# A change to a kernel

A Trainium2 kernel in raw Bass for eight cores. Each change is traced through the code before it is run; then its result is given, and at the end why.

## The inputs

From the reference program:

~~~python
kernel_name = 'mk_decoder_postln_d2_seqx_r8_44b737'
~~~

The reference program's inputs, by name, type and shape, before any split over the cores:

~~~text
x: float32 [32, 64, 256]
ctx_1024: float32 [32, 64, 128]
mask_BxS2_bf1: bool [32, 64]
L0_attn_Wq: float32 [256, 256]
L0_attn_Wk: float32 [16, 256]
L0_attn_Wv: float32 [16, 256]
L0_attn_Wo: float32 [256, 256]
L0_xattn_Wq: float32 [256, 2048]
L0_xattn_Wk: float32 [128, 2048]
L0_xattn_Wv: float32 [128, 2048]
L0_xattn_Wo: float32 [2048, 256]
L0_xattn_gq: float32 [128]
L0_xattn_gk: float32 [128]
L0_ffn_w_gate: int8 [256, 1024]
L0_ffn_w_up: int8 [256, 1024]
L0_ffn_w_down: int8 [1024, 256]
L0_ffn_s_gate: float32 [1024]
L0_ffn_s_up: float32 [1024]
L0_ffn_s_down: float32 [256]
L1_attn_Wq_c: float32 [256, 64]
L1_attn_Wq_up: float32 [64, 2048]
L1_attn_Wk: float32 [256, 128]
L1_attn_Wv: float32 [256, 128]
L1_attn_W_comp: float32 [4096, 128]
L1_attn_q_norm_w: float32 [128]
L1_attn_k_norm_w: float32 [128]
L1_attn_sink: float32 [16]
L1_attn_Wg: float32 [4, 512, 256]
L1_attn_Wo: float32 [1024, 256]
L1_xattn_Wq: float32 [256, 2048]
L1_xattn_Wk: float32 [128, 1024]
L1_xattn_Wv: float32 [128, 1024]
L1_xattn_Wo: float32 [2048, 256]
L1_ffn_wq_gate: int32 [704, 256]
L1_ffn_s_gate: float32 [704]
L1_ffn_wq_up: int32 [704, 256]
L1_ffn_s_up: float32 [704]
L1_ffn_wq_down: int32 [256, 704]
L1_ffn_s_down: float32 [256]
~~~

## The kernel

This version passes the check below. Parts that the changes do not touch are left out, as marked.

~~~python
from contextlib import ExitStack
import concourse.bass as bass
from concourse import mybir
F32 = mybir.dt.float32
BF16 = mybir.dt.bfloat16
F32R = mybir.dt.float32r
I32 = mybir.dt.int32
I8 = mybir.dt.int8
U8 = mybir.dt.uint8
ALU = mybir.AluOpType
ACT = mybir.ActivationFunctionType
AX = mybir.AxisListType
NCORES = 8
P = 128
B, T, D = 32, 64, 256
CB = B // NCORES
CN = CB * T
NT = CN // P
KD = D // P
H, HD = 16, 128
NP = H // 2
NU = H // 4
KV = 8
NB = 4
W1 = T + NB
# ... lines 26 to 31 left out
KEY_BANK = {("kt0", 2): 4, ("kt0", 3): 5, ("kt0", 6): 4, ("kt0", 7): 5}
def step_order():
    both = (0, 1)
    turned0, valued0 = (lambda p: [("vt0", p)] if p < NP else []), (lambda p: [("v0", p, j) for j in both])
    early = [("k0", i) for i in range(8)] + turned0(0) + turned0(1)
    for p in range(NP - 1):
        early += valued0(p) + turned0(p + 2)
    early += [("kt0", 0), ("kt0", 1)] + valued0(NP - 1)
# ... lines 40 to 51 stand in the diff
STEPS, STEP_AT = step_order()
LAST_V1 = {b: max((n for n in STEPS if n[0] == "v1" and STEP_AT[n][1] == b), key=STEPS.index) for b in (0, 1, 7)}
class Order:
    def __init__(self, eng, sem):
        self.eng, self.sem, self.n = eng, sem, 0
    def count(self, ins):
        ins.then_inc(self.sem, 1)
        self.n += 1
        return self.n
    def then(self, ins):
        self.eng.wait_ge(self.sem, self.count(ins))
def build(nc, a, out):
    ctx = ExitStack()
    step_no = {name: n for name, (n, _, _) in STEP_AT.items()}
    with ctx:
        def sb(name, shape, dt=F32):
            return ctx.enter_context(nc.sbuf_tensor(name, shape, dt))
        def sem(name):
            return ctx.enter_context(nc.semaphore(name))
# ... lines 71 to 74 left out
        def view(region, at, *shape):
# ... lines 76 to 78 left out
            v = region[:, at:at + n]
# ... lines 80 to 93 left out
        early = sb("early", [P, 456])
        late = sb("late", [P, 828])
        Y = sb("Y", [P, NT, D])
        VT = sb("VT", [P, 2, 2 * CN])
        Eflat = sb("E", [P, 2 * 8 * W1])
# ... lines 99 to 104 left out
        ones = sb("ones", [P, P])
# ... lines 106 to 117 left out
        cb = sb("cb", [P, 2, 8, NB + 1])
# ... lines 119 to 124 left out
        eps5, eps6, eps6b, minus128 = (eps[:, i:i + 1] for i in range(4))
        ps = ctx.enter_context(nc.psum_tensor("ps", [P, 8, 512], F32))
        XT, a0k_w, a0v_w = view(first, 0, KD, CN), view(first, 512, KD, P), view(first, 768, KD, 16)
        ident, causal, headmask, ctxT = view(early, 0, P), view(early, P, T), view(early, 192, 8), view(early, 200, CN)
        keep, blockmask, cols = view(late, 0, T), view(late, 64, NB), view(late, 68, 40)
        cos1, sin1, turn1 = view(late, 108, T), view(late, 172, T)[0:64], view(late, 236, T)
        sd0, sd1, sinkB = view(late, 300, D), view(late, 556, D), view(late, 812, H)
        HI, LO = view(HLr, 0, 1024), view(HLr, 1024, 1024)
        gq_c, gk_c, gqk_c = cols[:, 0:1], cols[:, 1:2], cols[:, 2:3]
        qw_c, kw_c, qkw_c = cols[:, 3:4], cols[:, 4:5], cols[:, 5:6]
# ... lines 135 to 137 left out
        x1v_w, x1o_w, x1k_w, up_w = view(S1, 0, KV, HD), view(S1, 1024, H, D), view(S1, 5120, KV, HD), view(S1, 6144, NU, 4, P)
        f1_f32, f1_tail = view(S1, 0, 4096), view(S1, 4096, D)
# ... lines 140 to 153 left out
        qcT, keysT, vals = view(S7, 0, CN), view(S7, 256, CB, W1), view(S7, 528, CB, HD)
        l1t1, l1t2, l1k = (view(S7, 1040 + CN * j, CN) for j in range(3))
        rotA, rotB = view(S7, 1808, 2, 2 * CN), view(S7, 2832, 2, 2 * CN)
        keysS = view(S7, 5136, CB, W1)
        x1q_hi = view(S7r, 1040, KD, H * HD)
        ckv, ckt, kwB = view(S7, 3856, HD)[0:16], view(S7, 3984, HD)[0:16], view(S7, 4112, HD)[0:16]
        cq_w, k1_w, v1_w = view(small, 0, KD, 64), view(small, 128, KD, HD), view(small, 384, KD, HD)
        raw0 = view(HL, 0, 1536).bitcast(I32)
# ... lines 162 to 170 left out
        E = Eflat[:].rearrange("p (r g k) -> p r g k", r=2, k=W1)
        ksq = view(S4, 0, 8, 512)
        x_hi, x_lo = (r[:, 0:KD * CN].rearrange("p (k n) -> p k n", k=KD) for r in (HI, LO))
        f1_raw = [f1_f32[:, 1408 * j:1408 * (j + 1)].rearrange("p (k n) -> p k n", n=FF1N) for j in range(2)]
        f1_parts = ((f1g, f1_raw[0], slice(0, P), (slice(None), slice(0, FF1N))),
                    (f1u, f1_raw[1], slice(0, P), (slice(None), slice(0, FF1N))),
                    (f1d, f1_f32[:, 2816:4096].rearrange("p (j n) -> p j n", n=D), slice(0, P), (slice(0, 5), slice(None))),
                    (f1d, f1_tail[0:64], slice(0, 64), (5, slice(None))))
        h_hi, h_lo = (r[:, KD * CN:2 * KD * CN].rearrange("p (k n) -> p k n", k=2) for r in (HI, LO))
        (d_x, d_first, d_early, d_a0, d_a0o, d_xv, d_xq, d_const, d_f0, d_l1, d_l1o, d_up, d_comp, d_x1, d_kw, d_x1q, d_f1, d_ck, d_out) = (
            sem("d_" + n) for n in ("x", "first", "early", "a0", "a0o", "xv", "xq", "const", "f0", "l1", "l1o", "up", "comp", "x1", "kw",
                                    "x1q", "f1", "ck", "out"))
# ... lines 183 to 189 stand in the diff
            sem("a0_" + n) for n in ("w", "qmm", "kmm", "vmm", "q", "k", "vbd", "kbd"))
        k_sq, k_red, k_ln, k_rs, k_norm = (sem("k_" + n) for n in ("sq", "red", "ln", "rs", "norm"))
        q_sq, q_sum, r_ln, r_row, r_T, r_rq = (sem(n) for n in ("q_sq", "q_sum", "r_ln", "r_row", "r_T", "r_rq"))
        rope_done, plain_done, rot_read = sem("rope_done"), sem("plain_done"), sem("rot_read")
        f0_cvt, f1_cvt, f1_hi, f1_int = (sem(n) for n in ("f0_cvt", "f1_cvt", "f1_hi", "f1_int"))
        q1_whi, q1_wlo, q1_xhi, q1_xlo = (sem("q1_" + n) for n in ("whi", "wlo", "xhi", "xlo"))
# ... lines 196 to 203 stand in the diff
        def unit(n, *more):
            U = Unit()
            U.s_done, U.s_free, U.exp, U.p_ready, U.t_done, U.pt_ready, U.o_done = (
                sem(f"{n}_{w}") for w in ("s_done", "s_free", "exp", "p_ready", "t_done", "pt_ready", "o_done"))
            return U, [sem(f"{n}_{w}") for w in more]
        U0, (U0.v_done, U0.ot_v) = unit("sa0", "v_done", "ot_v")
        U1, (U1.z_ready,) = unit("xa0", "z_ready")
# ... lines 211 to 216 left out
        def bank(i, n=512):
            return ps[:, i, 0:n]
        def step_bank(*step):
            return STEP_AT[step][1]
        def wait_copied(eng, *step):
            _, b, use = STEP_AT[step]
            eng.wait_ge(step_free[b], use)
# ... lines 224 to 226 left out
        def _(sp):
# ... lines 228 to 230 left out
            load(early[:], a["early"], d_early)
# ... lines 232 to 239 left out
            load(late[:], a["late"], d_const)
# ... lines 241 to 244 left out
            sp.wait_ge(step_mm, step_no["v0", NP - 1, 1] + 1)
# ... lines 246 to 249 left out
            sp.wait_ge(step_mm, step_no["q0", NP - 1] + 1)
# ... lines 251 to 255 left out
            sp.wait_ge(l_ckv, 1)
            for b in range(CB):
                sp.dma_start(vals[T:W1, b, :], ckv[NB * b:NB * b + NB, :]).then_inc(d_ck, 16)
            sp.wait_ge(step_mm, step_no["v1", NP - 1, 1] + 1)
            raw1 = f1_f32.bitcast(I32)
            load(raw1, a["f1"], d_f1)
            load(f1_tail[0:64].bitcast(I32), a["f1_tail"], d_f1)
# ... lines 263 to 268 left out
        def _(g):
            order = Order(g, g_own)
            g.memset(ones[:], 1.0).then_inc(const_g, 1)
# ... lines 272 to 281 left out
            for b in range(CB):
                g.tensor_tensor(kbd[:, b, :].rearrange("p (h k) -> p h k", k=T),
                                k0T[:, b * T:(b + 1) * T].unsqueeze(1).broadcast_to([P, 8, T]),
                                headmask.unsqueeze(2).broadcast_to([P, 8, T]), ALU.mult).then_inc(a0_kbd, 1)
            for i in range(8):
# ... lines 287 to 289 left out
                g.tensor_tensor(ksq[:, i, :], raw, raw, ALU.mult).then_inc(k_sq, 1)
# ... lines 291 to 295 left out
            for i in range(8):
                t, q = i % 2, i // 2
                raw = kraw[:, t, 4 * q:4 * q + 4, :]
                g.tensor_tensor(raw, raw, krs0[:, t, 4 * q:4 * q + 4].unsqueeze(2).broadcast_to([P, 4, HD]),
                                ALU.mult).then_inc(k_norm, 1)
# ... lines 301 to 304 left out
            for n, (w, src, p, at) in enumerate(f1_parts):
                g.wait_ge(f1_hi, n + 1)
                lo, hi = w[1][(p,) + at], w[0][(p,) + at].bitcast(F32)
# ... lines 308 to 315 left out
            for w in f1g + f1u:
                g.tensor_scalar(w[:, :, FF1N:FF1P], ones[:].rearrange("p (k n) -> p k n", k=KD), 0.0, None, ALU.mult).then_inc(f1_cvt, 1)
        @block.tensor
        def _(pe):
            mm = pe.matmul
            issued = []
            def step(*name):
                n = len(issued)
                assert STEPS[n] == name, (STEPS[n], name)
                issued.append(name)
                _, b, use = STEP_AT[name]
                if use >= 2:
                    pe.wait_ge(step_free[b], use - 1)
                return b
            def transposes(L):
                for t in range(NT):
                    pe.wait_ge(ln_done, NT * (L - 1) + t + 1)
                    for k in range(KD):
                        last = pe.transpose(ps[:, 7, k * CN + t * P:k * CN + (t + 1) * P], X[:, t, k * P:(k + 1) * P], ident)
                last.then_inc(xt_psum, 1)
            def cross_keys0(i):
                t, q = i % 2, i // 2
                b = step("k0", i)
# ... lines 339 to 342 left out
                mm(bank(b), ctxT[:, t * P:(t + 1) * P], xk_w[:, q * 512:(q + 1) * 512], start=True, stop=True).then_inc(step_mm, 1)
            def cross_keysT0(i):
                b = step("kt0", i)
                pe.wait_ge(k_norm, 2 * (i // 2) + 2)
                for l in range(2):
                    for t in range(NT):
                        last = pe.transpose(ps[:, b, l * CN + t * P:l * CN + (t + 1) * P], kraw[:, t, 2 * i + l, :], ident)
                last.then_inc(step_mm, 1)
            def values_turned(vt, slot, kv_w):
                b = step(vt, slot)
                for l in range(2):
                    last = mm(ps[:, b, l * CN:(l + 1) * CN], kv_w[:, 2 * slot + l, :], ctxT, start=True, stop=True, skip_group_check=True)
                last.then_inc(step_mm, 1)
            def values_out(vo, p, half, o_w, slot, shared):
                b = step(vo, p, half)
                wait_copied(pe, "vt" + vo[1], slot)
                for j in range(2):
                    for l in range(2):
                        s = 2 * half + j
                        x = VT[:, slot % 2, (p % 2 if shared else l) * CN + s * T:(p % 2 if shared else l) * CN + (s + 1) * T]
                        last = mm(ps[64 * l:64 * l + 64, b, j * D:(j + 1) * D], x, o_w[:, 2 * p + l, :], start=True, stop=True,
                                  skip_group_check=True)
                last.then_inc(step_mm, 1)
# ... lines 366 to 370 left out
            def values0(p):
                if p % 4 == 0:
                    pe.wait_ge(d_xo[p // 4], 16)
                for half in range(2):
                    values_out("v0", p, half, xo_w, p, False)
                turned0(p + 2)
            def turned1(gr):
                if gr == 0:
                    pe.wait_ge(d_x1, 16)
                values_turned("vt1", gr, x1v_w)
            def values1_pair(p):
                for half in range(2):
                    values_out("v1", p, half, x1o_w, p // 2, True)
            def keys1(i):
                b = step("k1", i)
                for l in range(2):
                    last = mm(ps[:, b, l * CN:(l + 1) * CN], x1k_w[:, 2 * i + l, :], ctxT, start=True, stop=True, skip_group_check=True)
                last.then_inc(step_mm, 1)
            def queries(name, i, w):
                b = step(name, i)
                for l in range(2):
                    h = 2 * i + l
                    for k in range(KD):
                        last = mm(ps[:, b, l * CN:(l + 1) * CN], w[:, k, h * HD:(h + 1) * HD], XT[:, k, :], start=k == 0, stop=k == 1,
                                  skip_group_check=True)
                last.then_inc(step_mm, 1)
# ... lines 397 to 403 left out
            def turned_sums(u):
                wait_copied(pe, "qr", u)
                wait_copied(pe, "qn", u)
                if u == 0:
                    pe.wait_ge(const_g, 7)
                    pe.wait_ge(y_read, 4)
                for i in range(2):
                    for a in range(2):
                        last = mm(ps[32 * a:32 * a + 32, scale_bank(2), 0:CN], picks[:, i, 3 - u:35 - u], SQ1[:, u % 2, i, a, :],
                                  start=u == 0 and i == 0, stop=u == NU - 1 and i == 1, skip_group_check=True)
                last.then_inc(q_sum, 1)
            def query_scales(n):
                m = (P, P, 64)[n]
                pe.wait_ge(r_row, n + 1)
                for t in range(NT):
                    last = pe.transpose(ps[:, scale_bank(n), t * P:t * P + m], rrows[n][0:m, t * P:(t + 1) * P], ident[0:m, 0:m])
                last.then_inc(r_T, 1)
            def score(U, u, b, w, keys, masked=False):
                if masked:
                    mm(bank(b), identb[:], vmaskb[:].rearrange("p q t l k -> p (q t l k)"), start=True, stop=False, skip_group_check=True)
                for q in range(2):
                    for t in range(NT):
                        for l in range(2):
                            h = 4 * u + 2 * q + l
                            for j in range(2):
# ... lines 429 to 431 left out
                                else:
                                    o = ps[64 * j:64 * j + 64, b + q, (t * 2 + l) * W1:(t * 2 + l + 1) * W1]
                                last = mm(o, qT[:, h, s * T:(s + 1) * T], keys(h, s), start=not masked, stop=True, skip_group_check=True)
                last.then_inc(U.s_done, 1)
            def turn_pairs(U, u):
                pe.wait_ge(U.p_ready, u + 1)
                for q in range(2):
                    for t in range(NT):
                        g = (q * NT + t) * 2
                        last = pe.transpose(ps[:, 2 + u % 2, (q * NT + t) * P:(q * NT + t + 1) * P],
                                            E64[:, u % 2, g:g + 2, :].rearrange("p l k -> p (l k)"), ident)
                last.then_inc(U.t_done, 1)
            def weigh_pairs(U, L, u):
# ... lines 445 to 447 left out
                for q in range(2):
                    for t in range(NT):
                        for j in range(2):
                            last = mm(ps[64 * j:64 * j + 64, 6, t * D:(t + 1) * D], PTx[:, u % 2, q, t, j * T:(j + 1) * T],
# ... lines 452 to 455 left out
            for k in range(KD):
                last = mm(ps[:, 2, 0:CN], a0k_w[:, k, :], XT[:, k, :], start=k == 0, stop=k == 1)
            last.then_inc(a0_kmm, 1)
            for b in range(CB):
                for j in range(2):
                    for k in range(KD):
                        last = mm(ps[64 * j:64 * j + 64, 3, b * 32 + 16 * j:b * 32 + 16 * j + 16], XT[:, k, b * T:(b + 1) * T],
                                  a0v_w[:, k, :], start=k == 0, stop=k == 1, skip_group_check=True)
            last.then_inc(a0_vmm, 1)
            def score0(u):
# ... lines 466 to 473 left out
                mm(bank(4 + u % 2), identb[:], causalb[:].rearrange("p h k -> p (h k)"), start=True, stop=False, skip_group_check=True)
                for j in range(2):
                    last = mm(ps[64 * j:64 * j + 64, 4 + u % 2, :], q0T[:, hf, t * P + 64 * j:t * P + 64 * j + 64], kbd[:, 2 * t + j, :],
# ... lines 477 to 481 left out
            for i in range(2):
                for k in range(KD):
                    last = mm(ps[:, 5, i * CN:(i + 1) * CN], a0q_w[:, k, i * P:(i + 1) * P], XT[:, k, :], start=k == 0, stop=k == 1,
# ... lines 485 to 495 left out
            for u in range(4):
                t, hf = divmod(u, 2)
                pe.wait_ge(U0.p_ready, u + 1)
                for m in range(4):
                    last = pe.transpose(ps[:, 3, m * P:(m + 1) * P], e0[:, u % 2, m * P:(m + 1) * P], ident)
# ... lines 501 to 505 left out
                for m in range(4):
                    for j in range(2):
                        last = mm(ps[32 * m:32 * m + 32, 2, j * T:(j + 1) * T], v0bd[:, 2 * t + j, :], PT0[:, m * P + j * T:m * P + (j + 1) * T],
# ... lines 509 to 518 left out
                last = mm(Yp[:, t, :], OT0[:, u % 2, :], a0o_w[:, hf, :], start=u == 0, stop=hf == 1, skip_group_check=True)
# ... lines 520 to 554 left out
            turned1(0)
            turned1(1)
# ... lines 557 to 560 left out
            values1_pair(0)
            values_out("v1", 1, 0, x1o_w, 0, True)
            transposes(2)
            values_out("v1", 1, 1, x1o_w, 0, True)
            def ffn(i, weights):
# ... lines 566 to 571 left out
                for j in range(nj + 2):
                    if j < nj:
                        if j >= 2:
                            pe.wait_ge(f_hid[i], j - 1)
                        for n, (w, x) in enumerate(gu):
                            if j == 0 and x is x_lo:
                                pe.wait_ge(f_xlo[i], 1)
                            for s in range(2):
                                for k in range(KD):
                                    last = mm(ps[:, 2 + 2 * s + j % 2, 0:CN], w[s][:, k, j * P:(j + 1) * P], x[:, k, :],
                                              start=n == 0 and k == 0, stop=n == len(gu) - 1 and k == 1, skip_group_check=True)
                        last.then_inc(f_mm[i], 1)
                    if j >= 2:
# ... lines 585 to 588 left out
                        for n, (h, w) in enumerate(downs):
                            if h is h_lo:
                                pe.wait_ge(f_hlo[i], q + 1)
                            for t in range(NT):
                                last = mm(Yp[:, t, :], h[0:m, q % 2, t * P:(t + 1) * P], w[2][0:m, q, :],
# ... lines 594 to 598 left out
            turned1(2)
            values1_pair(2)
            values_out("v1", 3, 0, x1o_w, 1, True)
            transposes(3)
            values_out("v1", 3, 1, x1o_w, 1, True)
            pe.wait_ge(xt_ready, 2)
            pe.wait_ge(d_l1, 16)
            for k in range(KD):
                for j in range(2):
                    last = mm(ps[64 * j:64 * j + 64, 2, 0:CN], cq_w[:, k, :], XT[:, k, :], start=k == 0, stop=k == 1, skip_group_check=True)
            last.then_inc(l_qcmm, 1)
            for k in range(KD):
                last = mm(ps[:, 3, 0:CN], k1_w[:, k, :], XT[:, k, :], start=k == 0, stop=k == 1)
            last.then_inc(l_kmm, 1)
            def score3(u):
                pe.wait_ge(rope_done, 2 * u + 2)
# ... lines 615 to 621 stand in the diff
            def compressed():
                pe.wait_ge(d_comp, 16)
                for n in range(4 * KD):
                    m4, k = divmod(n, KD)
                    for g in range(4):
                        m = 4 * m4 + g
                        last = mm(ps[32 * g:32 * g + 16, 5, 0:HD], XT[:, k, m:CN:16], comp_w[:, KD * m + k, :], start=n == 0,
# ... lines 629 to 643 stand in the diff
                first.then_inc(step_mm, 1)
# ... lines 645 to 650 stand in the diff
            compressed()
            pe.wait_ge(l_qc, 1)
# ... lines 653 to 669 stand in the diff
            def group_product(u):
                pe.wait_ge(U3.ot_v, u + 1)
                pe.wait_ge(U3.ot_a, u + 1)
                if u == 0:
                    pe.wait_ge(d_l1o, 16)
                    pe.wait_ge(r_rq, 3)
                    wait_copied(pe, *LAST_V1[7])
                else:
                    pe.wait_ge(g_cp, u)
                for half in range(KD):
                    for h in range(4):
                        last = mm(ps[:, 7, half * CN:(half + 1) * CN], wg_w[:, 4 * u + h, half * P:(half + 1) * P], OTu[:, u % 2, :, h, :],
                                  start=h == 0, stop=h == 3, skip_group_check=True)
                last.then_inc(g_mm, 1)
            def project(u):
                pe.wait_ge(g_cp, u + 1)
                if u == 0:
                    pe.wait_ge(y_read, 4)
                for half in range(KD):
                    for t in range(NT):
# ... lines 690 to 701 stand in the diff
                    for t in range(NT):
                        for l in range(2):
# ... lines 704 to 715 stand in the diff
                    for j in range(2):
                        o = bank(t).rearrange("p (q l m) -> p q l m", q=2, l=2)[:, :, :, j * T:(j + 1) * T]
                        last = mm(o, vals[0:W1, 2 * t + j, :], PTl[0:W1, :, t, :, j * T:(j + 1) * T], start=True, stop=True,
                                  skip_group_check=True)
                last.then_inc(U3.v_done, 1)
                if u + 2 < NU:
                    score3(u + 2)
# ... lines 723 to 735 left out
            for i in range(NP):
                b = step("q1", i)
# ... lines 738 to 741 left out
                for l in range(2):
                    h = 2 * i + l
                    for n, (w, x) in enumerate(((x1q_hi, x_hi), (x1q_lo, x_hi), (x1q_hi, x_lo))):
                        if x is x_lo and h == 0:
                            pe.wait_ge(q1_xlo, 1)
                        for k in range(KD):
                            last = mm(ps[:, b, l * CN:(l + 1) * CN], w[:, k, h * HD:(h + 1) * HD], x[:, k, :], start=n == 0 and k == 0,
                                      stop=n == 2 and k == 1, skip_group_check=True)
                last.then_inc(step_mm, 1)
# ... lines 751 to 763 left out
            for _ in range(3):
                mm(bank(0), ident, VO[:, 0, 0:2, :].rearrange("p b n -> p (b n)"), start=True, stop=True)
# ... lines 766 to 771 left out
        def _(act):
            act_ = act.activation
            def step_copy(dst, step):
                n, b, _ = STEP_AT[step]
                act.wait_ge(step_mm, n + 1)
                act_(dst, bank(b), ACT.Copy).then_inc(step_free[b], 1)
            def xt_copy(n):
                act.wait_ge(xt_psum, n)
                act_(XT.rearrange("p k n -> p (k n)"), bank(7), ACT.Copy).then_inc(xt_ready, 1)
            def ln_rstd(L):
                act.wait_ge(ln_var, L + 1)
                act_(std[:], mv[:, :, 1], ACT.Ln, bias=eps5).then_inc(ln_log, 1)
                act.wait_ge(ln_log, L + 1)
                act_(rstd[:], std[:], ACT.Exp, scale=-0.5).then_inc(ln_std, 1)
            def values_copy(vo, p, half):
                step_copy(VO[:, p, 2 * half:2 * half + 2, :].rearrange("p b n -> p (b n)"), (vo, p, half))
            def q_scales(n, scale, bias):
                m = (P, P, 64)[n]
                act.wait_ge(q_sum, (NU // 2, NU, 2 * NU)[n])
                act_(rrows[n][0:m], ps[0:m, scale_bank(n), 0:CN], ACT.Ln, scale=scale, bias=bias[0:m]).then_inc(r_ln, 1)
                act.wait_ge(r_ln, n + 1)
                act_(rrows[n][0:m], rrows[n][0:m], ACT.Exp, scale=-0.5).then_inc(r_row, 1)
            act.preload_act_table_set("natural_log_exp_and_others")
# ... lines 795 to 810 left out
            for u in range(4):
# ... lines 812 to 815 left out
                for p in (2 * u, 2 * u + 1):
                    if p < NP - 1:
                        values_copy("v0", p, 1)
# ... lines 819 to 822 left out
                if u == 1:
                    act.wait_ge(k_red, 8)
                    act_(kss[:], kss[:], ACT.Ln, scale=1.0 / HD, bias=eps5).then_inc(k_ln, 1)
                    act.wait_ge(k_ln, 1)
                    act_(krs0[:], kss[:], ACT.Exp, scale=-0.5).then_inc(k_rs, 1)
            def turned_keys(i):
                n, b, _ = STEP_AT["kt0", i]
                act.wait_ge(step_mm, n + 1)
                act_(kT0[:, 2 * i:2 * i + 2, :].rearrange("p h n -> p (h n)"), bank(b), ACT.Copy, scale=gqk_c).then_inc(step_free[b], 1)
# ... lines 832 to 835 left out
            values_copy("v0", NP - 1, 1)
# ... lines 837 to 853 left out
            def turned1(gr):
                step_copy(VT[:, gr % 2, :], ("vt1", gr))
# ... lines 856 to 862 left out
            act.wait_ge(step_mm, last_n + 1)
# ... lines 864 to 871 left out
            turned1(0)
            turned1(1)
# ... lines 874 to 876 left out
            values_copy("v1", 0, 0)
            ln_rstd(1)
            values_copy("v1", 0, 1)
            def ffn(i, sg, xt_no, L):
# ... lines 881 to 886 left out
                if i == 0:
                    values_copy("v1", 1, 1)
# ... lines 889 to 901 left out
                act.preload_act_table_set("natural_log_exp_and_others")
            ffn(0, sg0, 2, 2)
            turned1(2)
            values_copy("v1", 2, 0)
            ln_rstd(2)
            values_copy("v1", 2, 1)
            xt_copy(3)
            values_copy("v1", 3, 1)
            act.wait_ge(l_qcmm, 1)
            act_(qcT, ps[:, 2, 0:CN], ACT.Copy).then_inc(l_qc, 1)
            def plain_copy(u):
                n, b, _ = STEP_AT["qn", u]
                act.wait_ge(step_mm, n + 1)
# ... lines 915 to 919 left out
                act_(SQ1[:, u % 2, 1].rearrange("p a m -> p (a m)"), bank(b), ACT.Square).then_inc(step_free[b], 1)
            def turned_squares(u):
                _, b, _ = STEP_AT["qr", u]
                act.wait_ge(rot_read, u + 1)
                act_(SQ1[:, u % 2, 0].rearrange("p a m -> p (a m)"), bank(b), ACT.Square).then_inc(step_free[b], 1)
            act.wait_ge(l_kcp, 1)
            act_(l1k, ps[:, 3, 0:CN], ACT.Square).then_inc(l_ksq, 1)
            plain_copy(0)
            act.wait_ge(l_cksum, 1)
            act_(ckv, ckt, ACT.Square, accum_out=cks[:, 0:1]).then_inc(l_ckss, 1)
            act.wait_ge(l_ckss, 1)
            act_(cks[:, 1:2], cks[:, 0:1], ACT.Ln, scale=1.0 / HD, bias=eps6[0:16]).then_inc(l_ckln, 1)
            act.wait_ge(l_ckln, 1)
            act_(cks[:, 2:3], cks[:, 1:2], ACT.Exp, scale=-0.5).then_inc(l_ckrs, 1)
            act.wait_ge(const_v, 3)
            act_(sinkexp8[:], sinkexp8[:], ACT.Exp).then_inc(const_a, 1)
            act.wait_ge(l_ksum, 1)
            act_(l1k, ps[:, 2, 0:CN], ACT.Ln, scale=1.0 / HD, bias=eps6).then_inc(l_kln, 1)
            act.wait_ge(l_kln, 1)
            act_(l1k, l1k, ACT.Exp, scale=-0.5).then_inc(l_krs, 1)
# ... lines 940 to 948 stand in the diff
                act.wait_ge(U3.tanh, u + 1)
                for q in range(2):
                    for l in range(2):
# ... lines 952 to 967 stand in the diff
                if u >= 1:
                    act.wait_ge(U3.v_done, u)
                act_(PT[0:W1, :].rearrange("p (q m) -> p q m", q=2), ps[0:W1, 4:6, :], ACT.Copy).then_inc(U3.pt_ready, 1)
                act.wait_ge(U3.v_done, u + 1)
                if u >= 2:
                    act.wait_ge(U3.o_done, u - 1)
                act_(OTu[:, u % 2, 1].rearrange("p h m -> p (h m)"), bank(1), ACT.Copy).then_inc(U3.ot_a, 1)
                if u + 2 < NU:
                    exp3(u + 2)
                if u == 0:
                    act.wait_ge(d_x1q, 16)
                    act.wait_ge(rope_done, NP)
# ... lines 980 to 988 stand in the diff
                step_copy(kT1[:, 2 * k:2 * k + 2, :].rearrange("p h n -> p (h n)"), ("k1", k))
                if k == 2:
                    ln_rstd(3)
            act.wait_ge(xt_psum, 4)
            act_(x_hi.rearrange("p k n -> p (k n)"), bank(7), ACT.Copy).then_inc(q1_xhi, 1)
            for i in range(NP):
# ... lines 995 to 999 left out
            def ffn1_high(u):
                if u == 0:
                    act.wait_ge(f1_int, 5)
                for w, src, p, at in f1_parts[u:u + 1]:
                    act_(w[0][(p,) + at], src, ACT.Copy).then_inc(f1_hi, 1)
# ... lines 1005 to 1014 left out
        def _(v):
            order = Order(v, v_own)
            tt, ts_, red = v.tensor_tensor, v.tensor_scalar, v.tensor_reduce
            def layer_norm(L, scale_row=None, beside=None):
# ... lines 1019 to 1021 left out
                else:
                    tt(Y[:], Yp, scale_row.unsqueeze(1).broadcast_to([P, NT, D]), ALU.mult).then_inc(y_read, 1)
# ... lines 1024 to 1032 left out
                if beside:
                    beside()
                v.wait_ge(ln_std, L + 1)
                for t in range(NT):
                    ts_(X[:, t, :], Y[:, t, :], mv[:, t, 0:1], rstd[:, t:t + 1], ALU.subtract, ALU.mult).then_inc(ln_done, 1)
# ... lines 1038 to 1040 left out
            def step_wait(step):
                v.wait_ge(step_mm, step_no[step] + 1)
                return step_bank(*step)
            def values_copy(vo, p, half):
                b = step_wait((vo, p, half))
                v.tensor_copy(VO[:, p, 2 * half:2 * half + 2, :].rearrange("p b n -> p (b n)"), bank(b)).then_inc(step_free[b], 1)
            v.memset(minus128, -128.0)
# ... lines 1048 to 1051 left out
            order.then(v.tensor_copy(identb[:], ident))
# ... lines 1053 to 1063 left out
            def raw_keys(i):
                t, q = i % 2, i // 2
                b = step_wait(("k0", i))
                v.tensor_copy(kraw[:, t, 4 * q:4 * q + 4, :].rearrange("p h n -> p (h n)"), bank(b)).then_inc(step_free[b], 1)
            def key_sums(i):
                t, q = i % 2, i // 2
                v.wait_ge(k_sq, i + 1)
                red(kss[:, t, 4 * q:4 * q + 4], ksq[:, i, :].rearrange("p (h n) -> p h n", n=HD), AX.X, ALU.add).then_inc(k_red, 1)
# ... lines 1072 to 1081 left out
            def masks():
                order.then(ts_(vmaskb[:, 0, :, 0, :], vmask8[:], -1.0, 1e30, ALU.add, ALU.mult))
# ... lines 1084 to 1086 left out
            def sinks():
                order.then(ts_(sinkneg[:], sinkB, 0.0, -1.0, ALU.max, ALU.mult))
# ... lines 1089 to 1096 left out
            def divide0(u):
# ... lines 1098 to 1101 left out
                tt(e, e, over(rs[:], T), ALU.mult).then_inc(U0.p_ready, 1)
            raw_keys(0)
            v.wait_ge(d_a0, 16)
            for f in range(2):
                w = a0q_w[:, KD * f:KD * f + KD, :]
                order.then(tt(w, w, rot0[:, f, :].unsqueeze(1).broadcast_to([P, KD, D]), ALU.mult))
# ... lines 1108 to 1114 left out
            for u in range(4):
                values_copy("v0", 2 * u, 0)
# ... lines 1117 to 1122 left out
                if u == 2:
                    v.wait_ge(d_const, N_CONST)
                    order.then(tt(gqk_c, gq_c, gk_c, ALU.mult))
                    tt(qkw_c, qw_c, kw_c, ALU.mult).then_inc(const_v, 1)
# ... lines 1127 to 1130 left out
                if u < 3:
                    values_copy("v0", 2 * u + 1, 0)
            v.wait_ge(const_v, 2)
            def turned_keys(i):
                b = step_wait(("kt0", i))
                v.tensor_scalar(kT0[:, 2 * i:2 * i + 2, :].rearrange("p h n -> p (h n)"), bank(b), gqk_c, None,
                                ALU.mult).then_inc(step_free[b], 1)
            v.wait_ge(d_x, 16)
            layer_norm(0, beside=lambda: values_copy("v0", NP - 1, 0))
            for i in (3, 5, 6, 7):
                turned_keys(i)
            def softmax_max(U, u, beside=None):
# ... lines 1143 to 1147 left out
                if beside:
                    beside()
# ... lines 1150 to 1152 left out
            def softmax_scale(U, u):
                v.wait_ge(U.s_free, u + 1)
                tt(E64[:, u % 2], E64[:, u % 2], over(rq[:, u, :], T), ALU.mult).then_inc(U.z_ready, 1)
            def softmax_divide(U, u, masked=False):
# ... lines 1157 to 1160 left out
                if masked:
                    by_tile = rs[:].rearrange("p (q t l) -> p q t l", q=2, t=NT)
                    order.then(tt(by_tile, by_tile, anykey[:].unsqueeze(1).unsqueeze(3).broadcast_to([P, 2, NT, 2]), ALU.mult))
                tt(e, e, over(rs[:], T), ALU.mult).then_inc(U.p_ready, 1)
# ... lines 1165 to 1177 left out
            for i in range(NP - 1):
                b = step_wait(("q0", i))
                v.tensor_copy(qT[:, 2 * i:2 * i + 2, :].rearrange("p h n -> p (h n)"), bank(b)).then_inc(step_free[b], 1)
# ... lines 1181 to 1194 left out
            softmax_max(U1, 3, beside=lambda: query_scales(1)).then_inc(U1.s_free, 1)
# ... lines 1196 to 1200 left out
            values_copy("v1", 1, 0)
            def ffn(i, su, xt_no):
# ... lines 1203 to 1207 left out
                for j in range(nj + 1):
                    if j < nj:
                        m = sizes[j]
                        v.wait_ge(f_silu[i], j + 1)
                        v.scalar_tensor_tensor(out=silu_b[0:m, j % 2, :], in0=ps[0:m, 4 + j % 2, 0:CN], scalar=su[0:m, j:j + 1],
                                               in1=silu_b[0:m, j % 2, :], op0=ALU.mult, op1=ALU.mult).then_inc(f_hid[i], 1)
# ... lines 1214 to 1220 left out
            values_copy("v1", 3, 0)
# ... lines 1222 to 1226 left out
            v.wait_ge(l_kmm, 1)
            tt(r3(l1t1[0:64, :]), r3(ps[0:64, 3, 0:CN]), cosb, ALU.mult)
            tt(r3(l1t2[0:32, :]), r3(ps[32:64, 3, 0:CN]), sinb[32:64], ALU.mult)
            order.then(tt(r3(l1t2[32:64, :]), r3(ps[0:32, 3, 0:CN]), sinb[0:32], ALU.mult))
            v.tensor_copy(l1t1[64:P, :], ps[64:P, 3, 0:CN]).then_inc(l_kcp, 1)
            order.then(tt(l1t1[0:64, :], l1t1[0:64, :], l1t2[0:64, :], ALU.add))
            def rotate(u):
                b = step_wait(("qr", u))
                straight = tt(r3(rotA[:, u % 2, :]), r3(bank(b)), cosq, ALU.mult)
                straight.then_inc(rot_read, 1)
                b = step_wait(("qp", u))
                crossed = tt(r3(rotB[:, u % 2, :]), r3(bank(b)), turnq, ALU.mult)
                crossed.then_inc(step_free[b], 1)
                v.wait_ge(rot_read, u + 1)
                wait_copied(v, "qp", u)
                for q, rows in ((0, slice(0, 64)), (1, slice(64, P))):
                    h = 4 * u + 2 * q
                    tt(qT[rows, h:h + 2, :].rearrange("p h n -> p (h n)"), rotA[rows, u % 2, :], rotB[rows, u % 2, :],
                       ALU.add).then_inc(rope_done, 1)
            v.wait_ge(l_ckmm, 1)
            order.then(v.tensor_copy(ckt, ps[0:16, 5, 0:HD]))
            for g in range(1, 4):
                add = tt(ckt, ckt, ps[32 * g:32 * g + 16, 5, 0:HD], ALU.add)
                if g < 3:
# ... lines 1251 to 1258 stand in the diff
            rotate(1)
            v.wait_ge(l_krs, 1)
            v.wait_ge(l_kcp, 1)
# ... lines 1262 to 1268 stand in the diff
            rotate(2)
            rotate(3)
            query_scales(2)
            v.wait_ge(const_a, 1)
            def out_copy3(u):
                v.wait_ge(U3.v_done, u + 1)
# ... lines 1275 to 1277 left out
            def front3(u):
# ... lines 1279 to 1282 left out
                tt(e.rearrange("p (q g) k -> p q g k", q=2), ps[:, score_bank3(u):score_bank3(u) + 2, 0:4 * W1].rearrange("p q (g k) -> p q g k", k=W1),
                   rq[:, u, :].rearrange("p (q g) -> p q g", q=2).unsqueeze(3).broadcast_to([P, 2, 4, W1]), ALU.mult).then_inc(U3.s_free, 1)
            def compressed3(u):
# ... lines 1286 to 1288 left out
                order.then(tt(c[:, :, 0:NB], e[:, :, T:W1], blockmask.unsqueeze(1).broadcast_to([P, 8, NB]), ALU.add))
                order.then(v.tensor_copy(c[:, :, NB:NB + 1].rearrange("p g k -> p (g k)"), sink8[:, u, :]))
                order.then(red(mx[:], c, AX.X, ALU.max))
                tt(c, c, over(mx[:], NB + 1), ALU.subtract).then_inc(U3.cz, 1)
            def back3(u):
                e, sw, c = E[:, u % 2], E[:, u % 2, :, 0:T], cb[:, u % 2]
                v.wait_ge(U3.exp, 4 * u + 4)
                order.then(tt(sw, sw, keep.unsqueeze(1).broadcast_to([P, 8, T]), ALU.mult))
# ... lines 1297 to 1306 left out
                tt(e[:, :, T:W1], c[:, :, 0:NB], over(cinv[:], NB), ALU.mult)
                v.wait_ge(v_own, inverse)
                tt(sw, sw, over(rs[:], T), ALU.mult).then_inc(U3.p_ready, 1)
            def group_copy(u):
                v.wait_ge(g_mm, u + 1)
                if u >= 2:
                    v.wait_ge(U3.o_done, u - 1)
                v.tensor_copy(VT[:, u % 2, :], bank(7)).then_inc(g_cp, 1)
# ... lines 1315 to 1323 stand in the diff
                    group_copy(u - 1)
                if u + 1 < NU:
                    back3(u + 1)
                out_copy3(u)
                if u + 2 < NU:
                    front3(u + 2)
# ... lines 1330 to 1344 left out
def tables():
# ... lines 1346 to 1353 left out
    part = np.arange(D) % 16
    sign0 = np.where(part % 8 < 4, f(-1), f(1))
# ... lines 1356 to 1358 left out
    return {
        "ident": np.eye(P, dtype=f),
        "causal": np.where(seen, f(0), f(NEG)).astype(f),
        "keep": seen.astype(f),
        "blockmask": np.where(np.arange(NB)[None, :] * 16 + 15 < tok[:, None], f(0), f(NEG)).astype(f),
        "cos0": np.cos(fr0)[np.arange(D) // 16, part % 4].astype(f),
        "sin0": (np.sin(fr0)[np.arange(D) // 16, part % 4] * sign0).astype(f),
# ... lines 1366 to 1369 left out
def layouts(i):
# ... lines 1371 to 1396 left out
    plain = np.stack([np.concatenate([up4[:, :, 1, a][..., 64:], up4[:, :, 0, a][..., 64:]], 2) for a in range(2)], 2)
    up = np.concatenate([up[:, :, 0:2], plain, up[:, :, 2:4]], 2)
    a0_q = np.concatenate([qT[:, (heads + straight).ravel()], qT[:, (heads + partner).ravel()]], 0)
    shared = {
# ... lines 1401 to 1403 left out
        "late": side(c["keep"], c["blockmask"], columns(g["L0_xattn_gq"]), columns(g["L0_xattn_gk"]), gap,
# ... lines 1405 to 1423 left out
    own = [{"first": side(folded(xT[i]), a0_kv), "early": side(c["ident"], c["causal"], c["headmask"], ctxT[i]), "x": x[i],
# ... lines 1425 to 1437 left out
~~~

## The check

Each version is built for the chip and then run in the instruction-level simulator with its race detector on. The run must end, and the outputs must be finite and agree with the reference within bounds. A version can fail by a data race, a semaphore race, a deadlock, NaN or inf, wrong values, a read of memory that it has not written, or a refusal by the build. The simulator fills memory that was never written with NaN and refuses most reads of bytes that still belong to an earlier tile. The race detector takes semaphore waits and drains, with what follows from them, as order. Queue order serves between TensorE's matmuls and transposes, except in the row-tile case below; on another engine it does not order a compute instruction's write after an earlier compute instruction's read, whatever the distance. It also counts as data races, when nothing orders them, two engines on one PSUM bank and 32-partition quadrant, reads included; two matmuls from different row tiles of one tiling mode into one bank and quadrant; and two Pool instructions in which different Q7 cores both read or both write the same 16 partitions, the cores being counted from each operand's start partition. A wait on an engine's compute instruction covers its earlier compute instructions. Most reads of SBUF or PSUM bytes last written under another tensor's name are refused, padding included.

## Change 1, to the kernel above

~~~diff
--- before.py
+++ after.py
@@ -40,12 +40,15 @@
     turned1, valued1 = (lambda g: [("vt1", g)]), (lambda g: [("v1", p, j) for p in (2 * g, 2 * g + 1) for j in both])
     late = [("kt0", i) for i in range(2, 8)] + [("q0", i) for i in range(NP)]
     late += turned1(0) + turned1(1) + valued1(0) + turned1(2) + valued1(1)
-    rope = [(name, u) for u in range(NU) for name in ("qr", "qp", "qn")] + valued1(2) + turned1(3) + valued1(3)
+    rope = [(name, u) for u in range(NU) for name in ("qr", "qp", "qn")]
+    behind = valued1(2)[0:2] + [("va", 0)] + valued1(2)[2:4] + turned1(3) + valued1(3)
     rest = [("k1", i) for i in range(4)] + [("q1", i) for i in range(NP)]
-    steps, uses, at = early + late + rope + rest, {}, {}
-    threes = {name: (0, 1, 7)[n % 3] for n, name in enumerate(rope)}
+    steps, uses, at = early + late + rope + behind + rest, {}, {}
+    fixed = dict(KEY_BANK)
+    fixed.update(zip(rope, (0, 1, 7, 4, 5, 3, 0, 1, 7, 4, 5, 0)))
+    fixed.update({name: (1, 7, 0)[n % 3] for n, name in enumerate(behind)})
     for n, name in enumerate(steps):
-        b = KEY_BANK[name] if name in KEY_BANK else threes[name] if name in threes else (0, 1, 7)[n % 3] if n < len(early) else n % 2
+        b = fixed[name] if name in fixed else (0, 1, 7)[n % 3] if n < len(early) else n % 2
         uses[b] = uses.get(b, 0) + 1
         at[name] = (n, b, uses[b])
     return steps, at
@@ -183,7 +186,7 @@
         d_xk, d_xo = [sem(f"d_xk{i}") for i in range(2)], [sem(f"d_xo{i}") for i in range(2)]
         v_own, a_own, g_own = sem("v_own"), sem("a_own"), sem("g_own")
         const_v, const_g, const_a = sem("const_v"), sem("const_g"), sem("const_a")
-        step_mm, step_free = sem("step_mm"), {b: sem(f"step_free{b}") for b in (0, 1, 4, 5, 7)}
+        step_mm, step_free = sem("step_mm"), {b: sem(f"step_free{b}") for b in (0, 1, 3, 4, 5, 7)}
         xt_psum, xt_ready = sem("xt_psum"), sem("xt_ready")
         y_done, y_read, ln_var, ln_log, ln_std, ln_done = (sem(n) for n in ("y_done", "y_read", "ln_var", "ln_log", "ln_std", "ln_done"))
         a0_w, a0_qmm, a0_kmm, a0_vmm, a0_q, a0_k, a0_vbd, a0_kbd = (
@@ -196,8 +199,8 @@
         g_mm, g_cp = sem("g_mm"), sem("g_cp")
         f_xhi, f_xlo, f_mm, f_silu, f_hid, f_hhi, f_hlo, f_down = (
             [sem(f"f{i}_{n}") for i in range(2)] for n in ("xhi", "xlo", "mm", "silu", "hid", "hhi", "hlo", "down"))
-        (l_qcmm, l_qc, l_kmm, l_kcp, l_vmm, l_ckmm, l_cksum, l_ksq, l_ksum, l_kln, l_krs, l_keys, l_v, l_ckss, l_ckln, l_ckrs, l_ckv, l_ckT) = (
-            sem("l_" + n) for n in ("qcmm", "qc", "kmm", "kcp", "vmm", "ckmm", "cksum", "ksq", "ksum", "kln", "krs", "keys", "v", "ckss", "ckln",
+        (l_qcmm, l_qc, l_kmm, l_kcp, l_ckmm, l_cksum, l_ksq, l_ksum, l_kln, l_krs, l_keys, l_ckss, l_ckln, l_ckrs, l_ckv, l_ckT) = (
+            sem("l_" + n) for n in ("qcmm", "qc", "kmm", "kcp", "ckmm", "cksum", "ksq", "ksum", "kln", "krs", "keys", "ckss", "ckln",
                                     "ckrs", "ckv", "ckT"))
         class Unit:
             s_done = s_free = z_ready = tanh = exp = cz = cexp = p_ready = t_done = pt_ready = v_done = ot_a = ot_v = o_done = None
@@ -615,7 +618,10 @@
                 pe.wait_ge(plain_done, 2 * u + 2)
                 if u == 0:
                     pe.wait_ge(l_keys, 4)
-                    pe.wait_ge(l_v, 1)
+                    wait_copied(pe, "qn", 1)
+                if u == 1:
+                    wait_copied(pe, "qr", NU - 1)
+                    wait_copied(pe, "qp", NU - 1)
                 if u >= 2:
                     pe.wait_ge(U3.s_free, u)
                 score(U3, u, score_bank3(u), W1, lambda h, s: (keysT, keysS)[h // 2 % 2][:, s, :])
@@ -629,15 +635,16 @@
                                   stop=n == 4 * KD - 1, skip_group_check=True)
                 last.then_inc(l_ckmm, 1)
             def values3():
+                at = step("va", 0)
                 for b in range(CB):
                     for k in range(KD):
-                        last = mm(ps[0:64, 4, b * P:(b + 1) * P], XT[:, k, b * T:(b + 1) * T], v1_w[:, k, :], start=k == 0, stop=k == 1,
+                        last = mm(ps[0:64, at, b * P:(b + 1) * P], XT[:, k, b * T:(b + 1) * T], v1_w[:, k, :], start=k == 0, stop=k == 1,
                                   skip_group_check=True)
-                last.then_inc(l_vmm, 1)
-                pe.wait_ge(l_ksq, 1)
-                mm(ps[:, 2, 0:CN], ones[:], l1k, start=True, stop=True).then_inc(l_ksum, 1)
+                last.then_inc(step_mm, 1)
             def rope_pair(u):
                 qr, qp = step("qr", u), step("qp", u)
+                if u == 1:
+                    pe.wait_ge(l_cksum, 1)
                 for a in range(2):
                     first = mm(ps[:, qr, a * CN:(a + 1) * CN], up_w[0:64, u, a, :], qcT[0:64, :], start=True, stop=True, skip_group_check=True)
                     second = mm(ps[:, qp, a * CN:(a + 1) * CN], up_w[64:P, u, a, :], qcT[64:P, :], start=True, stop=True, skip_group_check=True)
@@ -645,6 +652,8 @@
                 second.then_inc(step_mm, 1)
             def plain(u):
                 qn = step("qn", u)
+                if u == 1:
+                    pe.wait_ge(l_kcp, 1)
                 for a in range(2):
                     last = mm(ps[:, qn, a * CN:(a + 1) * CN], up_w[0:64, u, 2 + a, :], qcT[0:64, :], start=True, stop=True, skip_group_check=True)
                 last.then_inc(step_mm, 1)
@@ -653,17 +662,20 @@
             pe.wait_ge(d_up, 16)
             rope_pair(0)
             plain(0)
-            values3()
+            pe.wait_ge(l_ksq, 1)
+            mm(ps[:, 2, 0:CN], ones[:], l1k, start=True, stop=True).then_inc(l_ksum, 1)
             rope_pair(1)
             plain(1)
+            turned_sums(0)
+            rope_pair(2)
+            plain(2)
             pe.wait_ge(l_ckv, 1)
-            pe.wait_ge(l_kcp, 1)
-            pe.transpose(ps[:, 3, 0:16], ckv, ident[0:16, 0:16]).then_inc(l_ckT, 1)
-            turned_sums(0)
-            for u in range(2, NU):
-                rope_pair(u)
-                plain(u)
-                turned_sums(u - 1)
+            pe.transpose(ps[:, 2, CN:CN + 16], ckv, ident[0:16, 0:16]).then_inc(l_ckT, 1)
+            turned_sums(1)
+            rope_pair(3)
+            plain(3)
+            turned_sums(2)
+            values1_pair(4)
             score3(0)
             turned_sums(NU - 1)
             score3(1)
@@ -690,12 +702,11 @@
                         last = mm(Yp[:, t, :], VT[:, u % 2, half * CN + t * P:half * CN + (t + 1) * P], wo_w[:, KD * u + half, :],
                                   start=u == 0 and half == 0 and t == 0, stop=u == NU - 1 and half == KD - 1, skip_group_check=True)
                 last.then_inc(y_done if u == NU - 1 else U3.o_done, 1)
-            values_out("v1", 4, 0, x1o_w, 2, True)
+            values3()
             query_scales(2)
-            values_out("v1", 4, 1, x1o_w, 2, True)
             values1_pair(5)
             turned1(3)
-            values1_pair(6)
+            values_out("v1", 6, 0, x1o_w, 3, True)
             for u in range(NU):
                 pe.wait_ge(U3.p_ready, u + 1)
                 for q in range(2):
@@ -704,12 +715,14 @@
                             last = pe.transpose(ps[0:W1, 4 + q, (t * 2 + l) * P:(t * 2 + l + 1) * P], E[:, u % 2, (q * NT + t) * 2 + l, :], ident)
                 last.then_inc(U3.t_done, 1)
                 if u == 0:
+                    values_out("v1", 6, 1, x1o_w, 3, True)
                     values1_pair(7)
                 if u >= 1:
                     group_product(u - 1)
                 pe.wait_ge(U3.pt_ready, u + 1)
                 if u == 0:
                     pe.wait_ge(d_ck, 16 * CB)
+                    wait_copied(pe, "va", 0)
                     for b in range(2):
                         wait_copied(pe, *LAST_V1[b])
                 for t in range(NT):
@@ -940,9 +953,13 @@
             for u in range(NU):
                 if u >= 1:
                     plain_copy(u)
+                if u == NU - 1:
+                    values_copy("v1", 4, 0)
                 turned_squares(u)
             q_scales(2, 1.0, eps6b)
-            def exp3(u):
+            act.preload_act_table_set("exp_and_others")
+            values_copy("v1", 4, 1)
+            def exp3(u, beside=None):
                 act.wait_ge(U3.s_free, u + 1)
                 sw = E[:, u % 2, :, 0:T]
                 act_(sw, sw, ACT.Tanh, scale=1.0 / 50.0).then_inc(U3.tanh, 1)
@@ -952,16 +969,17 @@
                         h = 4 * u + 2 * q + l
                         x = E[:, u % 2, 4 * q:4 * q + 4, 0:T].rearrange("p (t l) k -> p l t k", l=2)[:, l]
                         act_(x, x, ACT.Exp, scale=50.0, bias=sinkneg[:, h:h + 1]).then_inc(U3.exp, 1)
+                if beside:
+                    beside()
                 act.wait_ge(U3.cz, u + 1)
                 act_(cb[:, u % 2], cb[:, u % 2], ACT.Exp).then_inc(U3.cexp, 1)
-            values_copy("v1", 4, 0)
-            values_copy("v1", 4, 1)
+            def first_values():
+                values_copy("v1", 5, 0)
+                values_copy("v1", 5, 1)
+                turned1(3)
             exp3(0)
-            values_copy("v1", 5, 1)
-            turned1(3)
-            exp3(1)
+            exp3(1, first_values)
             values_copy("v1", 6, 0)
-            values_copy("v1", 6, 1)
             values_copy("v1", 7, 0)
             for u in range(NU):
                 act.wait_ge(U3.t_done, u + 1)
@@ -980,9 +998,11 @@
                     act.wait_ge(d_ck, 16 * CB)
                 cut = slice(512 * u, 512 * u + 512)
                 act_(x1q_hi[:, :, cut], x1q_w[:, :, cut], ACT.Copy).then_inc(q1_whi, 1)
-                act.wait_ge(d_f1, 32)
-                part = f1_f32[:, 1024 * u:1024 * u + 1024]
-                act_(part, part.bitcast(I32), ACT.Identity, bias=minus128).then_inc(f1_int, 1)
+                if u == 2:
+                    act.wait_ge(d_f1, 32)
+                for c in ((), (), (0, 1), (2, 3))[u]:
+                    part = f1_f32[:, 1024 * c:1024 * c + 1024]
+                    act_(part, part.bitcast(I32), ACT.Identity, bias=minus128).then_inc(f1_int, 1)
             act_(f1_tail[0:64], f1_tail[0:64].bitcast(I32), ACT.Identity, bias=minus128[0:64]).then_inc(f1_int, 1)
             act.preload_act_table_set("natural_log_exp_and_others")
             for k in range(4):
@@ -1251,8 +1271,6 @@
                     order.then(add)
             add.then_inc(l_cksum, 1)
             rotate(0)
-            v.wait_ge(l_vmm, 1)
-            v.tensor_copy(vals[0:T, :, :].rearrange("p b n -> p (b n)"), ps[0:T, 4, :]).then_inc(l_v, 1)
             v.wait_ge(l_ckrs, 1)
             v.wait_ge(d_kw, 16)
             v.scalar_tensor_tensor(out=ckv, in0=ckt, scalar=cks[:, 2:3], in1=kwB, op0=ALU.mult, op1=ALU.mult).then_inc(l_ckv, 1)
@@ -1262,7 +1280,7 @@
             v.scalar_tensor_tensor(out=keysT[:, :, 0:T], in0=r3(l1t1), scalar=qkw_c, in1=r3(l1k), op0=ALU.mult,
                                    op1=ALU.mult).then_inc(l_keys, 1)
             v.wait_ge(l_ckT, 1)
-            ts_(keysT[:, :, T:W1], ps[:, 3, 0:16].rearrange("p (b n) -> p b n", n=NB), qw_c, None, ALU.mult).then_inc(l_keys, 1)
+            ts_(keysT[:, :, T:W1], ps[:, 2, CN:CN + 16].rearrange("p (b n) -> p b n", n=NB), qw_c, None, ALU.mult).then_inc(l_keys, 1)
             v.wait_ge(l_keys, 2)
             for lower, upper in ((slice(0, 64), slice(64, P)), (slice(64, P), slice(0, 64))):
                 v.tensor_copy(keysS[lower], keysT[upper]).then_inc(l_keys, 1)
@@ -1315,9 +1333,11 @@
             front3(0)
             compressed3(0)
             front3(1)
-            values_copy("v1", 5, 0)
+            b = step_wait(("va", 0))
+            v.tensor_copy(vals[0:T, :, :].rearrange("p b n -> p (b n)"), ps[0:T, b, :]).then_inc(step_free[b], 1)
             back3(0)
             compressed3(1)
+            values_copy("v1", 6, 1)
             values_copy("v1", 7, 1)
             for u in range(NU):
                 if u >= 1:
~~~

### Trace

1. The diff, in order.
 - Step list: rope steps take banks 0,1,7 / 4,5,3 / 0,1,7 / 4,5,0 for u=0..3. The ten later steps, with new `("va",0)`, take 1,7,0 in turn.
 - `step_free` gains bank 3; `l_vmm` and `l_v` go.
 - `score3`: `l_v` goes; waits on `qn 1`, and on `qr 3`/`qp 3`, come in.
 - `values3` becomes a step on bank 0; the `ones` product moves out of it.
 - `rope_pair(1)` waits `l_cksum`; `plain(1)` waits `l_kcp`.
 - PE order changes; `ckT` moves from bank 3 to bank 2, columns CN:CN+16.
 - v1 4 is issued before `score3(0)`; v1 (6,1) moves behind the first PT transposes.
 - ACT: v1 (4,0), (4,1), v1 5 and `turned1(3)` move; a table preload is added; `f1_int` pieces go to u=2 and u=3.
 - DVE: the `vals` copy moves behind `front3(1)`; DVE takes v1 (6,1) and gives v1 (5,0) to ACT.

2. Does issue order meet the assert in `step`? PE issues qr0,qp0,qn0, then u=1, 2, 3, then (4,0),(4,1), va, (5,0),(5,1), vt1 3, (6,0), (6,1), (7,0),(7,1). That is `rope + behind`. Bank 0 gets va, vt1 3 and (7,0); bank 1 gets (4,0),(5,0),(6,0),(7,1); bank 7 gets (4,1),(5,1),(6,1). `LAST_V1` is therefore (7,0), (7,1) and (6,1) for banks 0, 1 and 7. The order agrees.

3. Bank 4 and 5 reuse. Uses 1 and 2 of bank 4 are kt0 2 and 6, so qr1 is use 3 (waits 2) and qr3 is use 4 (waits 3). Bank 5 is alike. Is the compressed product in bank 5 still being read when qp1 writes it? DVE's last such read is the `add` that increments `l_cksum`, and `rope_pair(1)` waits on it. FFN reads of banks 4 and 5 precede the DVE `ln_done` that `transposes(3)` waited for.

4. Bank 3 for qn1, use 1, has no `step_free` wait. Its earlier contents are the `l_kmm` product, read by DVE up to `l_kcp` and by ACT's Square (`l_ksq`). PE waits `l_ksq` before the `ones` product and `l_kcp` in `plain(1)`. Both readers are covered. Score bank numbers are in left-out lines; the new waits (`qn 1`, then `qr 3`/`qp 3`) fit pairs 2,3 and 4,5, and those names are freed by ACT's last Square or DVE's `crossed`.

5. Can `ckT` in bank 2 collide with ACT's `act_(l1k, ps[:, 2, 0:CN], ACT.Ln...)`? The Trainium skill's PSUM page says collisions go by bank and quadrant, so disjoint columns do not help. `l_ckv` follows only `l_ckrs`, which ACT issues before that Ln; that wait alone leaves the race open. But `turned_sums(0)` precedes the transpose and does `wait_copied(pe, "qr", 0)`. That increment comes from `turned_squares(0)`, in the ACT loop after `l_kln` and `l_krs`. The wait covers the earlier Ln, so the collision is excluded. DVE reads the new columns after `l_ckT`; `score3(0)` waits `l_keys` 4, behind that read.

6. The `ones` product into bank 2 follows `pe.wait_ge(l_qc, 1)`, so ACT's `qcT` read is finished. Its operand `l1k` is guarded by `l_ksq`.

7. Row tiles: qr and qn use rows 0:64, qp uses rows 64:128. Bank 4 sees only the first kind, bank 5 only the second, bank 1 only qp. Bank 0 has qr0, qr2, qn3, all rows 0:64; bank 7 has qn0, qn2. Each reuse also waits for its copy. No unordered pair of row tiles remains.

8. Deadlock in the rope. ACT reaches `turned_squares(0)` after `l_ksum`, which PE issues before u=1. Left-out lines of `plain_copy` may wait on `q_sum`; `turned_sums(0)` precedes rope 2 and `turned_sums(1)` rope 3, enough for waits of u-1. DVE waits `l_ckT` before `rotate(2)`; PE issues it after plain 2, needing only u=0 copies and `l_ckv`. Then qn3 on bank 0 waits `turned_squares(2)`, which needs `rotate(2)`, now free to run. ACT's (4,0) copy before `turned_squares(3)` needs PE past `turned_sums(2)` and bank 1 free from qp2; neither needs u=3 squares. The chain advances.

9. Deadlock in the tail. PE: va waits qn3; `query_scales(2)` waits ACT's `r_row`, issued before the (4,1) copy. (5,1) waits (4,1). vt1 3 waits DVE's va copy, behind `front3(1)`, which needs scores and scales already issued. ACT issues exp3(0), then exp3(1) with `first_values`; `turned1(3)` needs va freed, and DVE frees it before `back3(0)`. `cz` 2 comes after `back3(0)`, whose exponentials ACT has already issued. PE then waits p_ready 1, transposes, and issues (6,1) on bank 7, (7,0), and (7,1), which waits ACT's (6,0) copy. DVE's (6,1) and (7,1) copies sit behind `compressed3(1)`; ACT's (7,0) behind (6,0). No cycle appears.

10. Who writes `vals` before the U3 product? DVE copies rows 0:64 from bank 0 and increments `step_free[0]`; PE waits `wait_copied(pe, "va", 0)` and `d_ck`. With `l_v` gone this wait replaces it. Bank 0 is then reused by vt1 3 only after the copy. `XT` and `v1_w` are read later than before; the printed loads (`early`, `late`, `ckv`, f1 into `S1`) do not touch them, and the remaining loads are left out.

11. `VT[:, 1]` is overwritten by ACT's `turned1(3)` after `step_mm` of vt1 3, behind v1 2 and 3 on PE. `group_copy(0)` and `group_copy(1)` follow `g_mm`, behind v1 5 and 7. The TensorE page says matmuls complete in program order, so these reads are over.

12. `f1_int`: pieces 0,1 at u=2, 2,3 at u=3, then the tail: five increments, as `act.wait_ge(f1_int, 5)` expects. `d_f1` is waited first, and it follows step (7,1). The Exp/Tanh set is loaded after the Ln of `q_scales(2)`, and the log set is reloaded later.

13. The added step shifts later numbers by one. Counting 34 early, 25 late, 12 rope and 10 behind, k1 starts at n=81 on bank 1 rather than 80 on bank 0, and q1 7 lands on bank 0. Step copies and waits look the bank up by name. `group_product(3)` waits both `ot_v` and `ot_a`, freeing both banks if k1 follows it; that placement, and the waits before the closing `mm(bank(0), ident, ...)`, are left out.

14. No fault follows from the printed lines. The riskiest new access is `ckT` in bank 2 beside ACT's Ln, closed by `wait_copied(pe, "qr", u)` in `turned_sums(0)`; the parity shift is the residual doubt. The forecast is a pass.

Verdict before the run: it passes the check (chance of passing: 76 in 100).

### Result

The version passed the check. It also gave the right result on a Trainium2 chip.

## Why change 1 passed

A near version failed with a data race:

~~~text
PsumBankConflict: PSUM bank conflict (core 0): PE WRITE(ps) and the earlier DVE READ(ps) both use PSUM bank 5, partitions 0-31, and nothing orders them: the earlier instruction is DVE instruction #176 and engine PE is only synchronized with DVE instructions through #175.
Prior Instruction I-2453 : DVE TensorTensor wait:S[step_mm]>=70 out=[dt.float32@S7_set+3344:[[6144, 128], [1, 512]]] in=[dt.float32@ps_set+2560:[[4096, 128], [1, 512]], dt.float32@late_set+236:[[828, 128], [0, 8], [1, 64]]] op=AluOpType.mult  update:S[step_free5]++1
[cut]
~~~

From that version to this one:

~~~diff
--- before.py
+++ after.py
@@ -200,6 +200,6 @@
         f_xhi, f_xlo, f_mm, f_silu, f_hid, f_hhi, f_hlo, f_down = (
             [sem(f"f{i}_{n}") for i in range(2)] for n in ("xhi", "xlo", "mm", "silu", "hid", "hhi", "hlo", "down"))
-        (l_qcmm, l_qc, l_kmm, l_kcp, l_vmm, l_ckmm, l_cksum, l_ksq, l_ksum, l_kln, l_krs, l_keys, l_v, l_ckss, l_ckln, l_ckrs, l_ckv, l_ckT) = (
-            sem("l_" + n) for n in ("qcmm", "qc", "kmm", "kcp", "vmm", "ckmm", "cksum", "ksq", "ksum", "kln", "krs", "keys", "v", "ckss", "ckln",
+        (l_qcmm, l_qc, l_kmm, l_kcp, l_ckmm, l_cksum, l_ksq, l_ksum, l_kln, l_krs, l_keys, l_ckss, l_ckln, l_ckrs, l_ckv, l_ckT) = (
+            sem("l_" + n) for n in ("qcmm", "qc", "kmm", "kcp", "ckmm", "cksum", "ksq", "ksum", "kln", "krs", "keys", "ckss", "ckln",
                                     "ckrs", "ckv", "ckT"))
         class Unit:
@@ -622,4 +622,5 @@
                 if u == 1:
                     wait_copied(pe, "qr", NU - 1)
+                    wait_copied(pe, "qp", NU - 1)
                 if u >= 2:
                     pe.wait_ge(U3.s_free, u)
~~~

The easiest place to break is the bank sharing that the new table brings in: `qp` of `u=3` lands in bank 5, and DVE's `crossed` product in `rotate(3)` reads it there. In the near version PE writes bank 5 while that read is unordered. The message names the reader: `wait:S[step_mm]>=70` is step 69, `("qp", 3)`, and the output at 3344 is `rotB` slot 1 (2832 + 512). The printed part does not name the PE writer; it is likely `score3(1)`, where the added wait stands, but `score_bank3` is left out.

Of this version's two waits under `if u == 1:` in `score3`, the near version had only `wait_copied(pe, "qr", NU - 1)`. That count comes from ACT's Square, which waits for `rot_read`, set by `straight`, the instruction just before `crossed`. This fits "only synchronized with DVE instructions through #175". `turned_sums(NU-1)` waits for `qr` and `qn`, and `rope_done` 4 covers only the first two rotations, so neither helps.

The diff also drops the semaphores `l_vmm` and `l_v`, which nothing uses any more. Its one other line, `wait_copied(pe, "qp", NU - 1)`, waits for `step_free[5]` to reach 4, the increment carried by `crossed` itself. The deciding rule is the checker's: two engines on one bank and quadrant need an order, as the Trainium skill's PSUM page also says, and a wait on an engine's compute instruction covers that one and its earlier compute instructions, not a later one. Before the change the rope used only banks 0, 1 and 7.

The trace in hindsight. The forecast was right. Step 4 decided it: it names `qr 3`/`qp 3` and says they are freed by "ACT's last Square or DVE's `crossed`", though it rests on the left-out score banks. Step 14 ranks `ckT` in bank 2 as riskiest; that access is closed as step 5 says, while the near run broke at bank 5.

False words: step 5, "`l_ckv` follows only `l_ckrs`": it also follows `d_kw` and `rotate(0)`. Step 8, "needing only u=0 copies and `l_ckv`": `l_ksq`, `l_cksum`, `l_kcp` and the waits in `turned_sums(0)` also come before. Both conclusions stand.

Step 8's `plain_copy` waits and step 13's `k1` placement rested on left-out lines; the pass settles both for this version.

To carry over. When steps move to PSUM banks that a later stage writes, check each bank's last reader separately: a wait that reaches one read on an engine does not cover that engine's next read, in another bank.
